# A change to a kernel

A Trainium2 kernel in raw Bass. Each change is traced through the code before it is run; then its result is given, and at the end why.

## The inputs

From the reference program:

~~~python
kernel_name = 'mk_prb_d1_jaxref_r8_1775c2'
~~~

The reference program's inputs, by name, type and shape:

~~~text
L0_attn_hidden_states: float32 [8, 256, 128]
L0_attn_Wq: float32 [128, 128]
L0_attn_Wf: float32 [128, 128]
L0_attn_Wi: float32 [128, 128]
L0_attn_g_weight: float32 [128]
L0_attn_Wo: float32 [128, 128]
L0_ffn_centroids: float32 [8, 128]
L0_ffn_Wp: float32 [128, 128]
L0_ffn_bp: float32 [128]
L0_ffn_W1: float32 [8, 128, 512]
L0_ffn_b1: float32 [8, 512]
L0_ffn_W2: float32 [8, 512, 128]
L0_ffn_b2: float32 [8, 128]
~~~

## The kernel

This version passes the check below. Parts that the changes do not touch are left out, as marked.

~~~python
from contextlib import ExitStack
import numpy as np
import concourse.bass as bass
from concourse import mybir
F32 = mybir.dt.float32
F32R = mybir.dt.float32r
I32 = mybir.dt.int32
U32 = mybir.dt.uint32
ALU = mybir.AluOpType
ACT = mybir.ActivationFunctionType
AX = mybir.AxisListType
P = 128
def gla_and_routed_experts(
    nc: bass.Bass,
    x_in: bass.AP,
    wq_in: bass.AP,
    wf_in: bass.AP,
    wi_in: bass.AP,
    gw_in: bass.AP,
    wo_in: bass.AP,
    cent_in: bass.AP,
    wp_in: bass.AP,
# ... lines 23 to 28 left out
):
    BATCH, T, D = x_in.shape
    H = 8
    DK = D // H
    E, _, F = w1_in.shape
    N = BATCH * T
    NB = N // P
    GB = 2
    G = BATCH // GB
    GT = GB * T
    BPG = GT // P
    TOPK = 2
    TILES = (N * TOPK + E * (P - 1)) // P
    FC = F // P
    RING = 4
    BANK = 512
    TP = T + 2
    LN_EPS = RMS_EPS = 1e-5
    MAX_NORM, BALL_EPS, NORM_CAP = 0.95, 1e-7, 0.99
    ARG_MIN = float(np.float32(1.0) + np.float32(BALL_EPS))
    FAR = 1e30
    RSQRT_GUESS = float(0x5F3759DF)
    NEWTON = 3
    RMS_STEPS = 3 + 3 * NEWTON
    QUERIES_AT = 6
    RANK_AT = 12
    QSCALE = float(DK) ** -0.5
    assert D == P and GB == 2 and GT == BANK and F == BANK and TILES == 39 and DK * H == D
    ROWS_OUT = TOPK * N
    xs_dram = nc.dram_tensor("rows_by_expert", (TILES * P, D + 1), F32).ap()
    ys_dram = nc.dram_tensor("expert_rows_out", (ROWS_OUT, D), F32).ap()
    with ExitStack() as ctx:
        def sb(name, shape, dt=F32):
            return ctx.enter_context(nc.sbuf_tensor(name, shape, dt))
        def sem(name):
            return ctx.enter_context(nc.semaphore(name))
        pair = [ctx.enter_context(nc.psum_tensor(f"pair{i}", [P, GB, BANK], F32)) for i in range(2)]
        bank = [pair[i // 2][:, i % 2, :] for i in range(4)]
        bank += [ctx.enter_context(nc.psum_tensor(f"bank{i}", [P, BANK], F32)) for i in range(4, 8)]
        x_sb = sb("x_sb", [P, NB, D])
        xn = sb("xn", [P, NB, D + 1])
        xn_t = sb("xn_t", [P, G, GT])
        acc = x_sb
        stats = sb("stats", [P, NB, 6])
        mean_var = sb("mean_var", [P, NB, 2])
        var = sb("var", [P, NB])
# ... lines 75 to 87 left out
        b1 = sb("b1", [P, E, FC])
        b2 = sb("b2", [P, E, D])
        ident = sb("ident", [P, P])
        ones = sb("ones", [P, P])
        before = sb("before", [P, P])
        head_ones = sb("head_ones", [P, D])
# ... lines 94 to 110 left out
        o_t = sb("o_t", [P, GT])
        o_sq = sb("o_sq", [P, GT])
        rms = sb("rms", [P, 3, BPG])
        xp_t = sb("xp_t", [P, 2, GT])
# ... lines 115 to 145 left out
        xs_t = [sb(f"xs_t{i}", [P, P]) for i in range(2)]
        hg = [xn_t[:, i, :] for i in range(RING)]
        hb = [sb(f"hb{i}", [P, F]) for i in range(2)]
        yb = [sb(f"yb{i}", [P, D]) for i in range(RING)]
        y_rows = sb("y_rows", [P, TOPK, NB, D])
        spread_f = y_rows[:, 0, :, :]
# ... lines 152 to 174 left out
        s_dvh = sem("s_dvh")
        s_dvl = sem("s_dvl")
        s_gwo = sem("s_gwo")
        s_cp = sem("s_cp")
        s_cpt = sem("s_cpt")
        s_cpe = sem("s_cpe")
        s_route = sem("s_route")
        s_rank = sem("s_rank")
        s_pos = sem("s_pos")
        s_own = sem("s_own")
        s_sent = sem("s_sent")
        s_vb = sem("s_vb")
        s_again = sem("s_again")
        s_scan = sem("s_scan")
        s_qs = sem("s_qs")
        s_red = sem("s_red")
        s_qsum = sem("s_qsum")
        s_qv = sem("s_qv")
        s_ot = sem("s_ot")
        s_osq = sem("s_osq")
        s_att = sem("s_att")
        s_rms = sem("s_rms")
        s_acc = sem("s_acc")
        s_xs = [sem(f"s_xs{i}") for i in range(RING)]
        s_place = sem("s_place")
        s_w1 = sem("s_w1")
        s_b1t = sem("s_b1t")
        s_b1 = sem("s_b1")
        s_b1in = sem("s_b1in")
        s_ids = sem("s_ids")
        s_tr = sem("s_tr")
        s_xst = sem("s_xst")
        s_l1 = sem("s_l1")
        s_hb = sem("s_hb")
        s_hg = sem("s_hg")
        s_l2 = sem("s_l2")
        s_yb = sem("s_yb")
        s_ys = [sem(f"s_ys{i}") for i in range(RING)]
        s_yg = [sem(f"s_yg{g}") for g in range(G)]
        s_ysc = sem("s_ysc")
        s_ysum = sem("s_ysum")
# ... lines 216 to 219 left out
        LAG = 3
        ROUNDS = (TILES - LAG) // RING
# ... lines 222 to 225 left out
        def _(sp):
# ... lines 227 to 237 left out
            sp.dma_start(w2[:].rearrange("p e (c d) -> p e c d", c=FC),
                         w2_in.rearrange("e (c p) d -> p e c d", p=P)).then_inc(s_wexp, 16)
            sp.dma_start(b2[:].rearrange("p e f -> p (e f)"),
                         b2_in.rearrange("e f -> (e f)").partition_broadcast(P)).then_inc(s_wexp, 16)
            def load_rows(t, u):
                sp.dma_start(xs[u][:], xs_dram[bass.ds(t * P, P), :]).then_inc(s_xs[u], 16)
            sp.wait_ge(s_sent, 16 * TOPK * NB)
            for t in range(RING):
# ... lines 246 to 262 left out
            for g in range(G):
                if g < G - 1:
                    sp.wait_ge(s_fin, g + 1)
                else:
                    sp.wait_ge(s_acc, G)
                sp.dma_start(out_rows[:, g * BPG:(g + 1) * BPG, :], acc[:, g * BPG:(g + 1) * BPG, :]).then_inc(s_out, 16)
            sp.wait_ge(s_out, 16 * G)
        @block.gpsimd
        def _(pool):
            step = [0]
            def link(ins):
                step[0] += 1
                ins.then_inc(s_const, 1)
                pool.wait_ge(s_const, step[0])
            nc.gpsimd.memset(ones[:], 1.0).then_inc(s_const, 1)
            step[0] += 1
            link(nc.gpsimd.memset(ident[:], 0.0))
# ... lines 280 to 286 left out
            nc.gpsimd.memset(no_rows[:, D:D + 1].bitcast(I32), ROWS_OUT).then_inc(s_zero, 1)
            link(nc.gpsimd.affine_select(out=before[:], in_=ones[:], compare_op=ALU.is_gt, fill=0.0,
                                         base=0, pattern=[[1, P]], channel_multiplier=-1))
            link(nc.gpsimd.iota(iota_e[:], [[1, E]], base=0, channel_multiplier=0, allow_small_or_imprecise_dtypes=True))
            link(nc.gpsimd.iota(iota_e8[:], [[1, E]], base=E, channel_multiplier=0, allow_small_or_imprecise_dtypes=True))
            link(nc.gpsimd.iota(tile_row[:], [[P, TILES]], base=0, channel_multiplier=0, allow_small_or_imprecise_dtypes=True))
            link(nc.gpsimd.memset(not_first[:], 1.0))
            link(nc.gpsimd.memset(not_first[:, :, 0], 0.0))
            ho = head_ones[:].rearrange("p (h d) -> p h d", h=H)
            link(nc.gpsimd.affine_select(out=ho, in_=ones[:].rearrange("p (h d) -> p h d", h=H), compare_op=ALU.is_ge,
                                         fill=0.0, base=0, pattern=[[-DK, H], [0, DK]], channel_multiplier=1))
            link(nc.gpsimd.affine_select(out=ho, in_=ho, compare_op=ALU.is_ge,
# ... lines 299 to 316 left out
            for k in range(TOPK):
# ... lines 318 to 324 left out
                for n in range(NB):
                    nc.gpsimd.indirect_dma_start(
                        out=xs_dram, out_offset=bass.IndirectOffsetOnAxis(ap=pos[:, k, n:n + 1], axis=0),
                        in_=xn[:, n, :], in_offset=None).then_inc(s_sent, 16)
            last_row = pool.alloc_register("last_row")
            limit = pool.alloc_register("limit")
            pool.reg_mov(last_row, ROWS_OUT - 1)
            def return_rows(t, u):
                pool.wait_ge(s_yb, t + 1)
                pool.reg_add(limit, last_row, 0)
                nc.gpsimd.indirect_dma_start(
                    out=ys_dram, out_offset=bass.IndirectOffsetOnAxis(ap=place_y[u][:, 0:1], axis=0),
                    in_=yb[u][:], in_offset=None, bounds_check=pool.snap(limit, min_val=0, max_val=ROWS_OUT - 1), oob_is_err=False).then_inc(s_ys[u], 16)
            with pool.Fori(0, ROUNDS) as i:
                for u in range(RING):
                    return_rows(RING * i + u, u)
            for t in range(RING * ROUNDS, TILES):
                return_rows(t, t % RING)
            pool.wait_ge(s_acc, G - 1)
            for g in range(G):
                ns = slice(g * BPG, (g + 1) * BPG)
# ... lines 346 to 349 left out
        IDENT, EDGES, CONSTS = 3, 7, 19
        TURN_BANK = (0, 1, 2, 3)
        PP_BANK = (6,) * G
        I_F_Q_BANKS = ((3, 4, 5),) + ((6, 6, 6),) * (G - 1)
        @block.scalar
        def _(act):
# ... lines 356 to 360 left out
            def channel_major(g):
                act.wait_ge(s_xtp, g + 1)
                nc.scalar.copy(xn_t[:, g, :], bank[TURN_BANK[g]][:]).then_inc(s_xnt, 1)
            def routing_projection(g):
                act.wait_ge(s_wproj, 16 * 5)
                act.wait_ge(s_pp, g + 1)
                if g >= 2:
                    act.wait_ge(s_rp, g - 1)
                nc.scalar.activation(xp_t[:, g % 2], bank[PP_BANK[g]][:], ACT.Identity, bias=bp[:, 0:1])
                nc.scalar.activation(xp_sq[:, g % 2], bank[PP_BANK[g]][:], ACT.Square, bias=bp[:, 0:1]).then_inc(s_xp, 1)
# ... lines 371 to 393 left out
            def attention(g):
                act.wait_ge(s_ot, g + 1)
                nc.scalar.activation(o_sq[:], o_t[:], ACT.Square).then_inc(s_osq, 1)
            def turn(s, u):
                act.wait_ge(s_tr, s + 1)
                nc.scalar.copy(xs_t[u % 2][:], bank[4 + u % 2][:, 0:P]).then_inc(s_xst, 1)
            def gelu(t, u):
                act.wait_ge(s_hb, t + 1)
                nc.scalar.activation(hg[u], hb[u % 2][:], ACT.Gelu).then_inc(s_hg, 1)
            for g in range(1, G):
                routing_projection(g)
# ... lines 405 to 415 left out
            def steps(i):
                for u in range(RING):
                    s = RING * i + LAG + u
                    act.wait_ge(s_l1, s - 1)
                    turn(s, (LAG + u) % RING)
                    if not isinstance(s, int) or s > 4:
                        act.wait_ge(s_l2, s - 4)
                    gelu(s - 1, (LAG + u - 1) % RING)
# ... lines 424 to 428 left out
            for g in range(G):
                act.wait_ge(s_yg[g], 16 * TOPK)
                for k in range(TOPK):
                    for n in range(g * BPG, (g + 1) * BPG):
                        last = nc.scalar.activation(y_rows[:, k, n, :], y_rows[:, k, n, :], ACT.Copy, scale=weight[:, k, n:n + 1])
                last.then_inc(s_ysc, 1)
            attention(G - 1)
        @block.tensor
        def _(pe):
            pe.wait_ge(s_const, IDENT)
            def turn_group(g):
                pe.wait_ge(s_xn, g + 1)
                for j in range(BPG):
                    last = nc.tensor.transpose(bank[TURN_BANK[g]][:, j * P:(j + 1) * P], xn[:, g * BPG + j, 0:D], ident[:])
                last.then_inc(s_xtp, 1)
            def distances(g):
                pe.wait_ge(s_xp, g + 1)
                for j in range(BPG):
                    c = (g * BPG + j) * 2 * E
                    nc.tensor.matmul(bank[7][:, c:c + E], xp_t[:, g % 2, j * P:(j + 1) * P], cp_t[:], start=True, stop=True)
                    last = nc.tensor.matmul(bank[7][:, c + E:c + E + 1], xp_sq[:, g % 2, j * P:(j + 1) * P],
                                            ones[:, 0:1], start=True, stop=True)
                last.then_inc(s_rp, 1)
            turn_group(0)
            pe.wait_ge(s_wproj, 16 * 5)
            pe.wait_ge(s_xnt, 1)
            for w, b, done in zip((wi, wf, wq), I_F_Q_BANKS[0], (s_ip, s_fp, s_qp)):
                nc.tensor.matmul(bank[b][:], w[:], xn_t[:, 0, :], start=True, stop=True).then_inc(done, 1)
            nc.tensor.matmul(bank[PP_BANK[0]][:], wp[:], xn_t[:, 0, :], start=True, stop=True).then_inc(s_pp, 1)
            pe.wait_ge(s_cp, 1)
            nc.tensor.transpose(bank[7][:, 0:E], cent_p[:], ident[0:E, 0:E]).then_inc(s_cpe, 1)
            pe.wait_ge(s_cpt, 1)
            nc.tensor.matmul(bank[7][:, E:2 * E], ones[:], cp_sq[:], start=True, stop=True).then_inc(s_cpe, 1)
            pe.wait_ge(s_b1in, 16)
            nc.tensor.transpose(bank[7][:, 2 * E:2 * E + E * FC], b1_rows[:], ident[0:E * FC, 0:E * FC]).then_inc(s_b1t, 1)
            turn_group(1)
            turn_group(2)
            pe.wait_ge(s_v, 1)
            turn_group(3)
            def projections():
                pe.wait_ge(s_b1, 1)
                distances(0)
                for g in range(1, G):
                    pe.wait_ge(s_xp, g)
                    nc.tensor.matmul(bank[PP_BANK[g]][:], wp[:], xn_t[:, g, :], start=True, stop=True).then_inc(s_pp, 1)
                    yield
                    distances(g)
                for g in range(1, G):
                    for w, b, done, used, n in zip((wi, wf, wq), I_F_Q_BANKS[g], (s_ip, s_fp, s_qp), (s_q, s_v, s_gate), (g, g + 1, g + 1)):
                        pe.wait_ge(used, n)
                        nc.tensor.matmul(bank[b][:], w[:], xn_t[:, g, :], start=True, stop=True).then_inc(done, 1)
                        yield
            def ranks():
                pe.wait_ge(s_route, 1)
                pe.wait_ge(s_qv, 1)
                chosen = r_big[9][:].rearrange("p n e -> p (n e)")
                nc.tensor.matmul(bank[5][:, 0:NB * E], before[:], chosen, start=True, stop=True)
                nc.tensor.matmul(bank[5][:, NB * E:2 * NB * E], ones[:], chosen, start=True, stop=True).then_inc(s_rank, 1)
            def spread_v(g, j, done=s_vb):
                for b in range(GB):
                    rows = [d[:, bass.ds(g * GB + b, 1), :].rearrange("p o t -> p (o t)") for d in (dv_hi, dv_lo)]
                    ps = bank[2 * (j % 2) + b][:, BANK - TP:BANK] if b == 0 else bank[2 * (j % 2) + b][:, 0:TP]
                    nc.tensor.matmul(ps, spread[:, j, :], rows[0], start=True, stop=False)
                    last = nc.tensor.matmul(ps, spread[:, j, :], rows[1], start=False, stop=True)
                last.then_inc(done, 1)
            def project():
                for j in range(BPG):
                    nc.tensor.matmul(bank[6][:, j:j + 1], o_sq[:, j * P:(j + 1) * P], ones[:, 0:1], start=True, stop=True)
                for j in range(BPG):
                    last = nc.tensor.matmul(bank[7][:, j * D:(j + 1) * D], o_t[:, j * P:(j + 1) * P], gwo[:],
                                            start=True, stop=True)
                last.then_inc(s_att, 1)
            later = projections()
            def attention(g, first, last):
                if first:
                    pe.wait_ge(s_q, 1)
                nc.tensor.matmul(bank[5][:], head_ones[:], q_t[:, bass.ds(g, 1), :].rearrange("p o t -> p (o t)"),
                                 start=True, stop=True).then_inc(s_qsum, 1)
                for j in range(DK):
                    if j + 3 < DK or not last:
                        if first and j + 3 == DK:
                            pe.wait_ge(s_dvl, G)
                        pe.wait_ge(s_scan, g * DK + j + 2)
                        if j + 3 < DK:
                            spread_v(g, j + 3)
                        else:
                            spread_v(g + 1, j + 3 - DK)
                    pe.wait_ge(s_qs, g * DK + j + 1)
                    if j == 0 and not first:
                        pe.wait_ge(s_ot, g)
                    nc.tensor.matmul(bank[4][:], gather[:, j, :], qstate[:, j % 2], start=(j == 0),
                                     stop=(j == DK - 1)).then_inc(s_red, 1)
                    if j == 1 and not first and not last:
                        pe.wait_ge(s_osq, g)
                        project()
                    if first:
                        next(later, None)
                    if j == RANK_AT and first:
                        ranks()
            pe.wait_ge(s_const, CONSTS)
            pe.wait_ge(s_xnt, G)
            pe.wait_ge(s_gate, 1)
            pe.wait_ge(s_dvl, 1)
            spread_v(0, 0)
            spread_v(0, 1)
            pe.wait_ge(s_scan, 1)
            spread_v(0, 2)
            attention(0, True, False)
            pe.wait_ge(s_pos, 1)
            pe.wait_ge(s_q, G)
            pe.wait_ge(s_gwo, 1)
            with pe.Fori(1, G - 1) as g:
                attention(g, False, False)
            def turn(s, u):
                nc.tensor.transpose(bank[4 + u % 2][:, 0:P], xs[u][:, 0:D], ident[:]).then_inc(s_tr, 1)
            def layer1(t, u):
                pe.wait_ge(s_xst, t + 1)
                pe.wait_ge(s_w1, t + 1)
                for c in range(FC):
                    last = nc.tensor.matmul(bank[2 + u % 2][:, c * P:(c + 1) * P], w1_now[u % 2][:, c * P:(c + 1) * P],
                                            xs_t[u % 2][:], start=True, stop=True)
                last.then_inc(s_l1, 1)
            def layer2(t, u, e):
                pe.wait_ge(s_hg, t + 1)
                for c in range(FC):
                    last = nc.tensor.matmul(bank[6 + u % 2][:, 0:D], hg[u][:, c * P:(c + 1) * P],
                                            w2[:, bass.ds(e, 1), c * D:(c + 1) * D].rearrange("p o f -> p (o f)"),
                                            start=(c == 0), stop=(c == FC - 1))
                last.then_inc(s_l2, 1)
            def experts(t, n):
                regs = [pe.alloc_register(f"expert_{k}_{next(serial)}") for k in range(n)]
                pe.load(regs, own[0:1, bass.ds(t, n)])
                return [pe.snap(r, min_val=0, max_val=E - 1) for r in regs]
            pe.wait_ge(s_wexp, 48)
            pe.wait_ge(s_own, 1)
            pe.wait_ge(s_ot, G - 1)
            for t in range(2):
                pe.wait_ge(s_xs[t], 16)
                turn(t, t)
            pe.wait_ge(s_osq, G - 1)
            project()
            layer1(0, 0)
            pe.wait_ge(s_xst, 1)
            pe.wait_ge(s_xs[2], 16)
            turn(2, 2)
            layer1(1, 1)
            def steps(i):
                ex = experts(RING * i, RING)
                for u in range(RING):
                    s = RING * i + LAG + u
                    a, b, c = (LAG + u) % RING, (LAG + u - 1) % RING, u
                    pe.wait_ge(s_xs[a], 16 * (i + (LAG + u) // RING + 1))
                    pe.wait_ge(s_xst, s - 1)
                    turn(s, a)
                    pe.wait_ge(s_hb, s - 2)
                    layer1(s - 1, b)
                    if not isinstance(s, int) or s > 4:
                        pe.wait_ge(s_yb, s - 4)
                    layer2(s - 3, c, ex[u])
            pe.wait_ge(s_acc, G - 1)
            steps(0)
            with pe.Fori(1, ROUNDS) as i:
                steps(i)
            ex = experts(TILES - 3, 3)
            pe.wait_ge(s_hb, TILES - 2)
            layer1(TILES - 1, (TILES - 1) % RING)
            for t in range(TILES - 3, TILES):
                pe.wait_ge(s_yb, t - 1)
                layer2(t, t % RING, ex[t - TILES + 3])
            pe.wait_ge(s_yb, TILES)
            spread_v(G - 1, 1, s_again)
            attention(G - 1, False, True)
            pe.wait_ge(s_osq, G)
            project()
        @block.vector
        def _(dve):
            chain = [0]
            def link(ins):
                chain[0] += 1
                ins.then_inc(s_dve, 1)
                dve.wait_ge(s_dve, chain[0])
            V = nc.vector
            def rsqrt(y, x, t):
                yield V.tensor_scalar(t.bitcast(I32), x.bitcast(I32), 1, None, ALU.logical_shift_right)
                yield V.tensor_scalar(y.bitcast(I32), t.bitcast(I32), -1.0, RSQRT_GUESS, ALU.mult, ALU.add)
                for _ in range(NEWTON):
                    yield V.tensor_tensor(t, y, y, ALU.mult)
                    yield V.scalar_tensor_tensor(out=t, in0=t, scalar=-0.5, in1=x, op0=ALU.mult, op1=ALU.mult)
                    yield V.scalar_tensor_tensor(out=y, in0=t, scalar=1.5, in1=y, op0=ALU.add, op1=ALU.mult)
            def layernorm(first, last, between):
                for g in range(first, last):
                    dve.wait_ge(s_x[g], 16)
                    for n in range(g * BPG, (g + 1) * BPG):
                        ins = V.bn_stats(stats[:, n, :], x_sb[:, n, :])
                        if n < last * BPG - 1:
                            next(between, None)
                ns = slice(first * BPG, last * BPG)
                link(ins)
                for n in range(first * BPG, last * BPG):
                    ins = V.bn_aggr(mean_var[:, n, :], stats[:, n, :])
                link(ins)
                link(V.tensor_scalar(var[:, ns], mean_var[:, ns, 1], LN_EPS, None, ALU.add))
                for ins in rsqrt(rstd[:, ns], var[:, ns], halves[:, ns]):
                    n = settled(ins)
                    next(between, None)
                    dve.wait_ge(s_dve, n)
                for g in range(first, last):
                    for n in range(g * BPG, (g + 1) * BPG):
                        ins = V.tensor_scalar(xn[:, n, 0:D], x_sb[:, n, :], mean_var[:, n, 0:1], rstd[:, n:n + 1],
                                              ALU.subtract, ALU.mult)
                    ins.then_inc(s_xn, 1)
                for _ in between:
                    pass
            def settled(ins):
                chain[0] += 1
                ins.then_inc(s_dve, 1)
                return chain[0]
            def centroids():
# ... lines 647 to 659 left out
                dve.wait_ge(s_dve, n)
                V.tensor_scalar(cent_p[:], cent[:], cent_s[:, 3:4], None, ALU.mult).then_inc(s_cp, 1)
                yield
                yield
# ... lines 664 to 673 left out
                dve.wait_ge(s_b1t, 1)
                n = settled(V.tensor_scalar(c_n2[:], bank[7][:, E:2 * E], NORM_CAP, None, ALU.min))
                yield
                dve.wait_ge(s_dve, n)
# ... lines 678 to 680 left out
            def queries(g):
                dve.wait_ge(s_sigq, g + 1)
                V.scalar_tensor_tensor(out=q_t[:, g, :], in0=bank[I_F_Q_BANKS[g][2]][:], scalar=QSCALE, in1=sig_q[:, g % 2],
                                       op0=ALU.mult, op1=ALU.mult).then_inc(s_q, 1)
# ... lines 685 to 687 left out
            def tok(i):
                return r_tok[i][:].unsqueeze(2).to_broadcast([P, NB, E])
            def exp(a):
                return a[:].unsqueeze(1).to_broadcast([P, NB, E])
            def routing():
# ... lines 693 to 713 left out
                dve.wait_ge(s_dve, n)
                n = settled(V.tensor_scalar(r_tok[5][:], r_tok[4][:], NORM_CAP, None, ALU.min))
                yield
                dve.wait_ge(s_dve, n)
# ... lines 718 to 726 left out
                dve.wait_ge(s_dve, n)
                n = settled(V.tensor_scalar(r_big[4][:], r_big[3][:], BALL_EPS, None, ALU.add))
                yield
                dve.wait_ge(s_dve, n)
# ... lines 731 to 739 left out
                dve.wait_ge(s_dve, n)
                hot = (r_big[7], r_big[8])
                arg = r_big[0]
                for k in range(TOPK):
                    n = settled(V.tensor_reduce(m12[:, k, :], arg[:], AX.X, ALU.min))
                    yield
                    dve.wait_ge(s_dve, n)
                    n = settled(V.tensor_tensor(r_big[2][:], arg[:], m12[:, k, :].unsqueeze(2).to_broadcast([P, NB, E]), ALU.is_equal))
                    yield
                    dve.wait_ge(s_dve, n)
                    n = settled(V.scalar_tensor_tensor(out=r_big[3][:], in0=r_big[2][:], scalar=-float(E), in1=exp(iota_e8),
                                                op0=ALU.mult, op1=ALU.add))
                    yield
                    dve.wait_ge(s_dve, n)
                    n = settled(V.tensor_reduce(r_tok[7][:], r_big[3][:], AX.X, ALU.min))
                    yield
                    dve.wait_ge(s_dve, n)
                    n = settled(V.tensor_tensor(hot[k][:], exp(iota_e), tok(7), ALU.is_equal))
                    yield
                    dve.wait_ge(s_dve, n)
                    if k == 0:
                        n = settled(V.scalar_tensor_tensor(out=r_big[1][:], in0=hot[0][:], scalar=FAR, in1=arg[:], op0=ALU.mult, op1=ALU.add))
                        yield
                        dve.wait_ge(s_dve, n)
                        arg = r_big[1]
                V.tensor_tensor(r_big[9][:], hot[0][:], hot[1][:], ALU.add).then_inc(s_route, 1)
                n = settled(V.tensor_scalar(u_a[:], m12[:], 1.0, None, ALU.subtract))
                yield
                dve.wait_ge(s_dve, n)
                n = settled(V.scalar_tensor_tensor(out=u_b[:], in0=m12[:], scalar=1.0, in1=u_a[:], op0=ALU.add, op1=ALU.mult))
                yield
                dve.wait_ge(s_dve, n)
                for ins in rsqrt(u_a[:], u_b[:], u_c[:]):
                    n = settled(ins)
                    yield
                    dve.wait_ge(s_dve, n)
                n = settled(V.tensor_tensor(u_c[:], u_a[:], u_b[:], ALU.mult))
                yield
                dve.wait_ge(s_dve, n)
                n = settled(V.tensor_tensor(u_b[:], u_c[:], m12[:], ALU.add))
                yield
                dve.wait_ge(s_dve, n)
                n = settled(V.reciprocal(u_a[:, 1, :], u_b[:, 1, :]))
                yield
                dve.wait_ge(s_dve, n)
                n = settled(V.tensor_tensor(r_tok[0][:], u_b[:, 0, :], u_a[:, 1, :], ALU.mult))
                yield
                dve.wait_ge(s_dve, n)
                n = settled(V.tensor_scalar(r_tok[1][:], r_tok[0][:], 1.0, None, ALU.add))
                yield
                dve.wait_ge(s_dve, n)
                n = settled(V.reciprocal(weight[:, 0, :], r_tok[1][:]))
                yield
                dve.wait_ge(s_dve, n)
                n = settled(V.tensor_tensor(weight[:, 1, :], r_tok[0][:], weight[:, 0, :], ALU.mult))
                yield
                dve.wait_ge(s_dve, n)
                dve.wait_ge(s_rank, 1)
                rank = bank[5][:, 0:NB * E].rearrange("p (n e) -> p e n", e=E)
                total = bank[5][:, NB * E:2 * NB * E].rearrange("p (n e) -> p e n", e=E)
                n = settled(V.tensor_copy(tot[:], total))
                yield
                dve.wait_ge(s_dve, n)
                n = settled(V.tensor_tensor_scan(inc[:].rearrange("p e n -> p (e n)"), not_first[:].rearrange("p e n -> p (e n)"),
                                          tot[:].rearrange("p e n -> p (e n)"), 0.0, ALU.mult, ALU.add))
                yield
                dve.wait_ge(s_dve, n)
                V.tensor_tensor(exc[:], inc[:], tot[:], ALU.subtract)
                n = settled(V.tensor_scalar(cnt_i[:, 0, :], inc[:, :, NB - 1], float(P - 1), None, ALU.add))
                yield
                dve.wait_ge(s_dve, n)
                SH = P.bit_length() - 1
                n = settled(V.tensor_scalar(cnt_i[:, 1, :], cnt_i[:, 0, :], SH, SH, ALU.logical_shift_right, ALU.logical_shift_left))
                yield
                dve.wait_ge(s_dve, n)
                n = settled(V.tensor_copy(pad_f[:, 0, :], cnt_i[:, 1, :]))
                yield
                dve.wait_ge(s_dve, n)
                n = settled(V.tensor_tensor_scan(pad_f[:, 1, :], ones[:, 0:E], pad_f[:, 0, :], 0.0, ALU.mult, ALU.add))
                yield
                dve.wait_ge(s_dve, n)
# ... lines 821 to 829 left out
                for k in range(TOPK):
                    n = settled(V.tensor_tensor(r_big[2][:], hot[k][:], inc[:].rearrange("p e n -> p n e"), ALU.mult))
                    yield
                    dve.wait_ge(s_dve, n)
# ... lines 834 to 843 left out
                dve.wait_ge(s_dve, n)
                n = settled(V.tensor_scalar(own_s[:, 1, :], own_s[:, 0, :], float(E - 1), None, ALU.min))
                yield
                dve.wait_ge(s_dve, n)
                V.tensor_copy(own[:, 0:TILES], own_s[:, 1, :]).then_inc(s_own, 1)
            def scans(g, j):
                n = g * DK + j
                dve.wait_ge(s_vb, n + 1)
                if not isinstance(n, int) or n >= 4:
                    dve.wait_ge(s_qs, n - 3)
                V.tensor_tensor_scan(state[:, j % 4].rearrange("p b t -> p (b t)"),
                                     gate[:, bass.ds(g * GB, GB), :].rearrange("p b t -> p (b t)"),
                                     pair[j % 2][:].rearrange("p b t -> p (b t)")[:, BANK - TP:BANK + TP], 0.0, ALU.mult, ALU.add).then_inc(s_scan, 1)
            def times_q(g, j):
                n = g * DK + j
                dve.wait_ge(s_scan, n + 1)
                if not isinstance(n, int) or n >= 2:
                    dve.wait_ge(s_red, n - 1)
                V.tensor_tensor(qstate[:, j % 2].rearrange("p (b t) -> p b t", b=GB), state[:, j % 4, :, 1:T + 1],
                                q_t[:, bass.ds(g, 1), :].rearrange("p o (b t) -> p (o b) t", b=GB),
                                ALU.mult).then_inc(s_qs, 1)
            def finish(g):
                done = RMS_STEPS * g
                dve.wait_ge(s_att, g + 1)
                V.tensor_scalar(rms[:, 0, :], bank[6][:, 0:BPG], 1.0 / D, RMS_EPS, ALU.mult, ALU.add).then_inc(s_rms, 1)
                yield
                dve.wait_ge(s_rms, done + 1)
                for k, ins in enumerate(rsqrt(rms[:, 1, :], rms[:, 0, :], rms[:, 2, :])):
                    ins.then_inc(s_rms, 1)
                    yield
                    dve.wait_ge(s_rms, done + k + 2)
                for j in range(BPG):
                    n = bass.ds(g * BPG + j, 1)
                    ins = V.scalar_tensor_tensor(out=acc[:, n, :].rearrange("p o d -> p (o d)"), in0=bank[7][:, j * D:(j + 1) * D],
                                                 scalar=rms[:, 1, j:j + 1], in1=x_sb[:, n, :].rearrange("p o d -> p (o d)"),
                                                 op0=ALU.mult, op1=ALU.add)
                ins.then_inc(s_acc, 1)
            def attention(g, first, last, between, start, each):
                for j in range(DK):
                    if j + 1 < DK:
                        scans(g, j + 1)
                    elif not last:
                        if first:
                            dve.wait_ge(s_gate, G)
                        scans(g + 1, 0)
                    if j >= start:
                        for _ in range(each):
                            next(between, None)
                    times_q(g, j)
                    if first and j % 3 == 0 and QUERIES_AT <= j < QUERIES_AT + 3 * (G - 1):
                        queries((j - QUERIES_AT) // 3 + 1)
                    if j >= start:
                        for _ in range(each):
                            next(between, None)
                    if j == 1:
                        dve.wait_ge(s_qsum, g + 1)
                        V.tensor_tensor(q_v[:].rearrange("p (b t) -> p b t", b=GB), bank[5][:].rearrange("p (b t) -> p b t", b=GB),
                                        v_t[:, bass.ds(g * GB, GB), 2:T + 2], ALU.mult).then_inc(s_qv, 1)
                for _ in between:
                    pass
                dve.wait_ge(s_red, (g + 1) * DK)
                dve.wait_ge(s_qv, g + 1)
                V.tensor_tensor(o_t[:], bank[4][:], q_v[:], ALU.add).then_inc(s_ot, 1)
            dve.wait_ge(s_gate, 1)
            scans(0, 0)
            attention(0, True, False, routing(), 4, 3)
            with dve.Fori(1, G - 1) as g:
                attention(g, False, False, finish(g - 1), 2, 1)
            def take_weights(t, u, e):
                V.tensor_copy(w1_now[u % 2][:], w1[:, bass.ds(e, 1), :].rearrange("p o f -> p (o f)")).then_inc(s_w1, 1)
            def take_places(t, u):
                V.tensor_copy(place[u][:], xs[u][:, D:D + 1].bitcast(U32)).then_inc(s_place, 1)
            def bias1(t, u, e):
                dve.wait_ge(s_l1, t + 1)
                V.tensor_tensor(hb[u % 2][:].rearrange("p (c t) -> p c t", c=FC), bank[2 + u % 2][:].rearrange("p (c t) -> p c t", c=FC),
                                b1[:, bass.ds(e, 1), :].rearrange("p o c -> p (o c)").unsqueeze(2).to_broadcast([P, FC, P]),
                                ALU.add).then_inc(s_hb, 1)
            def bias2(t, u, e):
                dve.wait_ge(s_place, t + 1)
                V.tensor_copy(place_y[u][:], place[u][:])
                dve.wait_ge(s_l2, t + 1)
                V.tensor_tensor(yb[u][:], bank[6 + u % 2][:, 0:D], b2[:, bass.ds(e, 1), :].rearrange("p o f -> p (o f)"), ALU.add).then_inc(s_yb, 1)
            def experts(t, n):
                regs = [dve.alloc_register(f"expert_{k}_{next(serial)}") for k in range(n)]
                dve.load(regs, own[0:1, bass.ds(t, n)])
                return [dve.snap(r, min_val=0, max_val=E - 1) for r in regs]
            dve.wait_ge(s_wexp, 48)
            dve.wait_ge(s_own, 1)
            ex = experts(0, 3)
            take_weights(0, 0, ex[0])
            take_weights(1, 1, ex[1])
            for t in range(3):
                dve.wait_ge(s_xs[t], 16)
                take_places(t, t)
            for _ in finish(G - 2):
                pass
            bias1(0, 0, ex[0])
            take_weights(2, 2, ex[2])
            bias1(1, 1, ex[1])
            def steps(i):
                ex = experts(RING * i, RING + LAG)
                for u in range(RING):
                    s = RING * i + LAG + u
                    a, b, c = (LAG + u) % RING, (LAG + u - 1) % RING, u
                    dve.wait_ge(s_l1, s - 1)
                    take_weights(s, a, ex[u + LAG])
                    dve.wait_ge(s_hg, s - 2)
                    bias1(s - 1, b, ex[u + LAG - 1])
                    dve.wait_ge(s_xs[a], 16 * (i + (LAG + u) // RING + 1))
                    if not isinstance(s, int) or s > 3:
                        dve.wait_ge(s_yb, s - 3)
                    take_places(s, a)
                    if not isinstance(i, int):
                        dve.wait_ge(s_ys[c], 16 * i)
                    bias2(s - 3, c, ex[u])
            steps(0)
            with dve.Fori(1, ROUNDS) as i:
                steps(i)
            ex = experts(TILES - 3, 3)
            dve.wait_ge(s_hg, TILES - 2)
            bias1(TILES - 1, (TILES - 1) % RING, ex[2])
            for t in range(TILES - 3, TILES):
                dve.wait_ge(s_ys[t % RING], 16 * (t // RING))
                bias2(t, t % RING, ex[t - TILES + 3])
            dve.wait_ge(s_again, 1)
            attention(G - 1, False, True, iter(()), DK, 0)
            dve.wait_ge(s_fin, G)
            for _ in finish(G - 1):
                pass
_INS = ["L0_attn_hidden_states", "L0_attn_Wq", "L0_attn_Wf", "L0_attn_Wi", "L0_attn_g_weight", "L0_attn_Wo",
        "L0_ffn_centroids", "L0_ffn_Wp", "L0_ffn_bp", "L0_ffn_W1", "L0_ffn_b1", "L0_ffn_W2", "L0_ffn_b2"]
def kernel(**inputs):
    import numpy as _np
    import concourse.bacc as _bacc
    from concourse import mybir as _mybir
    from concourse.bass_utils import run_bass_kernel_spmd as _run
    nc = _bacc.Bacc("TRN2", target_bir_lowering=False, num_devices=1)
    arrays, args = {}, []
    for name in _INS:
        a = _np.ascontiguousarray(inputs[name])
        arrays[f"in_{name}_dram"] = a
        args.append(nc.dram_tensor(f"in_{name}_dram", a.shape, _mybir.dt.from_np(a.dtype), kind="ExternalInput").ap())
    shape = inputs["L0_attn_hidden_states"].shape
    args.append(nc.dram_tensor("out_0_dram", shape, _mybir.dt.float32, kind="ExternalOutput").ap())
    gla_and_routed_experts(nc, *args)
# ... lines 989 to 991 left out
~~~

## The check

Each version is built for the chip and then run in the instruction-level simulator with its race detector on. The run must end, and the outputs must be finite and agree with the reference within bounds. A version can fail by a data race, a semaphore race, a deadlock, NaN or inf, wrong values, a read of memory that it has not written, or a refusal by the build. The simulator fills memory that was never written with NaN and refuses most reads of bytes that still belong to an earlier tile.

## Change 1, to the kernel above

~~~diff
--- before.py
+++ after.py
@@ -51,7 +51,7 @@
     NEWTON = 3
     RMS_STEPS = 3 + 3 * NEWTON
     QUERIES_AT = 6
-    RANK_AT = 12
+    RANK_AT = 10
     QSCALE = float(DK) ** -0.5
     assert D == P and GB == 2 and GT == BANK and F == BANK and TILES == 39 and DK * H == D
     ROWS_OUT = TOPK * N
@@ -192,6 +192,7 @@
         s_qv = sem("s_qv")
         s_ot = sem("s_ot")
         s_osq = sem("s_osq")
+        s_ms = sem("s_ms")
         s_att = sem("s_att")
         s_rms = sem("s_rms")
         s_acc = sem("s_acc")
@@ -493,7 +494,8 @@
                 last.then_inc(done, 1)
             def project():
                 for j in range(BPG):
-                    nc.tensor.matmul(bank[6][:, j:j + 1], o_sq[:, j * P:(j + 1) * P], ones[:, 0:1], start=True, stop=True)
+                    last = nc.tensor.matmul(bank[6][:, j:j + 1], o_sq[:, j * P:(j + 1) * P], ones[:, 0:1], start=True, stop=True)
+                last.then_inc(s_ms, 1)
                 for j in range(BPG):
                     last = nc.tensor.matmul(bank[7][:, j * D:(j + 1) * D], o_t[:, j * P:(j + 1) * P], gwo[:],
                                             start=True, stop=True)
@@ -551,7 +553,7 @@
             def layer2(t, u, e):
                 pe.wait_ge(s_hg, t + 1)
                 for c in range(FC):
-                    last = nc.tensor.matmul(bank[6 + u % 2][:, 0:D], hg[u][:, c * P:(c + 1) * P],
+                    last = nc.tensor.matmul(bank[u % 2][:, 0:D], hg[u][:, c * P:(c + 1) * P],
                                             w2[:, bass.ds(e, 1), c * D:(c + 1) * D].rearrange("p o f -> p (o f)"),
                                             start=(c == 0), stop=(c == FC - 1))
                 last.then_inc(s_l2, 1)
@@ -565,13 +567,13 @@
             for t in range(2):
                 pe.wait_ge(s_xs[t], 16)
                 turn(t, t)
-            pe.wait_ge(s_osq, G - 1)
-            project()
             layer1(0, 0)
             pe.wait_ge(s_xst, 1)
             pe.wait_ge(s_xs[2], 16)
             turn(2, 2)
             layer1(1, 1)
+            pe.wait_ge(s_osq, G - 1)
+            project()
             def steps(i):
                 ex = experts(RING * i, RING)
                 for u in range(RING):
@@ -585,7 +587,6 @@
                     if not isinstance(s, int) or s > 4:
                         pe.wait_ge(s_yb, s - 4)
                     layer2(s - 3, c, ex[u])
-            pe.wait_ge(s_acc, G - 1)
             steps(0)
             with pe.Fori(1, ROUNDS) as i:
                 steps(i)
@@ -596,7 +597,9 @@
                 pe.wait_ge(s_yb, t - 1)
                 layer2(t, t % RING, ex[t - TILES + 3])
             pe.wait_ge(s_yb, TILES)
+            pe.wait_ge(s_acc, G - 1)
             spread_v(G - 1, 1, s_again)
+            spread_v(G - 1, 2, s_again)
             attention(G - 1, False, True)
             pe.wait_ge(s_osq, G)
             project()
@@ -763,6 +766,18 @@
                         dve.wait_ge(s_dve, n)
                         arg = r_big[1]
                 V.tensor_tensor(r_big[9][:], hot[0][:], hot[1][:], ALU.add).then_inc(s_route, 1)
+                sides = [weights(), places(hot)]
+                for _ in range(8):
+                    next(sides[0])
+                    yield
+                while sides:
+                    for side in list(sides):
+                        try:
+                            next(side)
+                            yield
+                        except StopIteration:
+                            sides.remove(side)
+            def weights():
                 n = settled(V.tensor_scalar(u_a[:], m12[:], 1.0, None, ALU.subtract))
                 yield
                 dve.wait_ge(s_dve, n)
@@ -794,6 +809,7 @@
                 n = settled(V.tensor_tensor(weight[:, 1, :], r_tok[0][:], weight[:, 0, :], ALU.mult))
                 yield
                 dve.wait_ge(s_dve, n)
+            def places(hot):
                 dve.wait_ge(s_rank, 1)
                 rank = bank[5][:, 0:NB * E].rearrange("p (n e) -> p e n", e=E)
                 total = bank[5][:, NB * E:2 * NB * E].rearrange("p (n e) -> p e n", e=E)
@@ -864,7 +880,7 @@
                                 ALU.mult).then_inc(s_qs, 1)
             def finish(g):
                 done = RMS_STEPS * g
-                dve.wait_ge(s_att, g + 1)
+                dve.wait_ge(s_ms, g + 1)
                 V.tensor_scalar(rms[:, 0, :], bank[6][:, 0:BPG], 1.0 / D, RMS_EPS, ALU.mult, ALU.add).then_inc(s_rms, 1)
                 yield
                 dve.wait_ge(s_rms, done + 1)
@@ -872,6 +888,7 @@
                     ins.then_inc(s_rms, 1)
                     yield
                     dve.wait_ge(s_rms, done + k + 2)
+                dve.wait_ge(s_att, g + 1)
                 for j in range(BPG):
                     n = bass.ds(g * BPG + j, 1)
                     ins = V.scalar_tensor_tensor(out=acc[:, n, :].rearrange("p o d -> p (o d)"), in0=bank[7][:, j * D:(j + 1) * D],
@@ -922,7 +939,7 @@
                 dve.wait_ge(s_place, t + 1)
                 V.tensor_copy(place_y[u][:], place[u][:])
                 dve.wait_ge(s_l2, t + 1)
-                V.tensor_tensor(yb[u][:], bank[6 + u % 2][:, 0:D], b2[:, bass.ds(e, 1), :].rearrange("p o f -> p (o f)"), ALU.add).then_inc(s_yb, 1)
+                V.tensor_tensor(yb[u][:], bank[u % 2][:, 0:D], b2[:, bass.ds(e, 1), :].rearrange("p o f -> p (o f)"), ALU.add).then_inc(s_yb, 1)
             def experts(t, n):
                 regs = [dve.alloc_register(f"expert_{k}_{next(serial)}") for k in range(n)]
                 dve.load(regs, own[0:1, bass.ds(t, n)])
@@ -935,27 +952,33 @@
             for t in range(3):
                 dve.wait_ge(s_xs[t], 16)
                 take_places(t, t)
-            for _ in finish(G - 2):
-                pass
             bias1(0, 0, ex[0])
             take_weights(2, 2, ex[2])
             bias1(1, 1, ex[1])
+            last_finish = finish(G - 2)
+            def between(i):
+                if isinstance(i, int):
+                    next(last_finish, None)
             def steps(i):
                 ex = experts(RING * i, RING + LAG)
                 for u in range(RING):
                     s = RING * i + LAG + u
                     a, b, c = (LAG + u) % RING, (LAG + u - 1) % RING, u
                     dve.wait_ge(s_l1, s - 1)
+                    between(i)
                     take_weights(s, a, ex[u + LAG])
+                    between(i)
                     dve.wait_ge(s_hg, s - 2)
                     bias1(s - 1, b, ex[u + LAG - 1])
                     dve.wait_ge(s_xs[a], 16 * (i + (LAG + u) // RING + 1))
                     if not isinstance(s, int) or s > 3:
                         dve.wait_ge(s_yb, s - 3)
+                    between(i)
                     take_places(s, a)
                     if not isinstance(i, int):
                         dve.wait_ge(s_ys[c], 16 * i)
                     bias2(s - 3, c, ex[u])
+                    between(i)
             steps(0)
             with dve.Fori(1, ROUNDS) as i:
                 steps(i)
@@ -965,7 +988,7 @@
             for t in range(TILES - 3, TILES):
                 dve.wait_ge(s_ys[t % RING], 16 * (t // RING))
                 bias2(t, t % RING, ex[t - TILES + 3])
-            dve.wait_ge(s_again, 1)
+            dve.wait_ge(s_again, 2)
             attention(G - 1, False, True, iter(()), DK, 0)
             dve.wait_ge(s_fin, G)
             for _ in finish(G - 1):
~~~

### Trace

**Step 1, hunks in order.**
- RANK_AT 12 to 10: `ranks()` on PE runs two trips earlier in attention(0). Bank 5, s_route, s_qv, s_rank.
- New semaphore s_ms.
- `project()`: the last bank 6 matmul increments s_ms; s_att still follows bank 7.
- `layer2` writes bank[u % 2] (0, 1) in place of 6, 7.
- `project()` for group G-2 moves below `layer1(1, 1)`.
- The PE wait on s_acc G-1 moves from before `steps(0)` to after the tiles; `spread_v(G - 1, 2, s_again)` is added.
- `routing()` is split: `weights()` and `places(hot)` are interleaved after eight steps of weights.
- `finish`: first wait is s_ms; s_att is awaited before bank 7 is read.
- `bias2` reads bank[u % 2].
- `finish(G - 2)` is spread over `steps(0)` by `between(i)`.
- DVE waits s_again 2.

Constants: GT=512, GB=2 give T=256, TP=258; D=128, H=8 give DK=16; TURN_BANK has four entries, so G=4.

**Step 2, does RANK_AT=10 with the new interleave deadlock on s_rank?** `ranks()` at PE j=10 follows `pe.wait_ge(s_qs, 11)` and `pe.wait_ge(s_scan, 12)`. DVE gives both by times_q(10). DVE takes six routing steps per j from j=4, three before times_q, so 36+3=39 steps precede times_q(10). Let R be the step that emits s_route. Steps R to R+7 are weights 1 to 8, R+8 is weights 9, and R+9 is the first of places, which waits s_rank. Safety needs R+9 ≥ 40, so R ≥ 31.

Part of routing's head is left out, but the passing version bounds R. There weights yielded 20 times (2+11+7), so s_rank was awaited at step R+20, while PE j=12 needed times_q(12), after 48+3=51 steps. It did not hang, so R+20 ≥ 52 and R ≥ 32. The new condition holds.

**Step 3, the opposite side: can PE block too early on s_route?** While PE stands at j=10, spreads up to 13 exist and s_red reaches 11. DVE can run scans(13) and times_q(12) in j=12. `queries(3)` at j=12 needs the q projection of group 3, which is the 12th `next(later)`, at PE j=11, not yet reached. So s_route must come within 51 steps.

The printed loop adds 6+5 yields before it. The hidden stretches total about 40 lines at three or four lines per instruction; with one rsqrt of 11 yields, R is near 37, and a second would leave it in the forties. That is an estimate, but it falls under 51. The 11th `next(later)` at j=10 waits `s_v` 4, whose producer is left out; i3 needs s_q 3, from queries(2) at DVE j=9, and that is reached.

**Step 4, bank 5.** `ranks()` waits s_qv 1, so q_v has read the qsum. The next bank 5 write is attention(1)'s qsum, behind `pe.wait_ge(s_pos, 1)`. The s_pos increment is in a left-out line; positions are a product of the ranks, and the order of that code within places is unchanged.

**Step 5, do weights and places clobber each other?** Weights touches u_a, u_b, u_c, m12, r_tok[0], r_tok[1], weight. Places, as printed, writes tot, inc, exc, cnt_i, pad_f, r_big[2], own_s, own. No overlap is printed; some lines of places are left out. Each generator has its own `n`, and `settled` returns the absolute count, so each wait still covers its own producer even with the other's increments between. `hot` is passed; both functions are bound before attention(0) consumes routing. StopIteration removes a side, and its trailing wait or own copy has then been emitted. `for _ in between` drains the rest.

**Step 6, layer2 in banks 0 and 1: who still owns them?** In attention(G-2) PE issued spreads (G-1, 0), (G-1, 1), (G-1, 2) at j=13, 14, 15. The last, in banks 0 and 1, waited s_scan 2·16+17=49, which is scans(3, 0). So no DVE read is pending when layer2(0) writes. The waiting (G-1, 2) data is destroyed.

Is it rebuilt? `spread_v(G - 1, 2, s_again)` rewrites bank 0 columns 254:512 and bank 1 columns 0:258 with start=True, the full span of the scan. DVE waits s_again 2 before attention(G-1), whose j=0 runs scans(3, 1) and j=1 scans(3, 2). PE's spread (3, 3) waits s_scan 50 and (3, 4) waits 51, so neither overwrites unread data. Both s_again increments come from PE matmuls, which the Trainium skill says complete in program order.

**Step 7, layer2 double buffering.** Tile t=s-3 uses bank t%2, last used by t-2=s-5. `pe.wait_ge(s_yb, s - 4)` covers tiles to s-5. First trips t=0 and 1 need none. Middle t=10: s=13, s_yb 9 covers tile 8. Tail t=38: s_yb 37 covers tile 36. RING is even, so u%2 equals t%2. bias2 reads the same index after s_l2 t+1. Layer1 keeps 2 and 3, turn 4 and 5: no collision. The rebuilding spreads follow s_yb 39, after bias1 and bias2 of all tiles on DVE's FIFO.

**Step 8, the moved project and removed s_acc wait.** `project()` for group 2 writes banks 6 and 7. finish(1) read them before s_ot 3, which PE awaits. After this, nothing writes 6 or 7 until the last project, now behind `pe.wait_ge(s_acc, G - 1)`. So reads by finish(2) in steps(0) are undisturbed. o_t and o_sq remain until group 3, which DVE starts after s_again.

Can it deadlock? PE needs s_w1 2 for layer1(1), given before finish. DVE's first `between` waits s_ms 3, from project, which only needs s_osq 3 from ACT after s_ot 3. PE's steps(0) then needs s_hb 1, and DVE issued bias1(0), bias1(1) earlier. No cycle.

**Step 9, finish drained in time?** It has 1+11 yields, so 13 `next` calls finish it. `between` runs 4×4=16 times in steps(0); the 13th is u=3's first. In the Fori, i is no int, so nothing is emitted. s_rms starts at 12·2=24. s_acc 3 is produced before PE, pool or SP needs it.

**Step 10, s_ms.** It is incremented by the eighth-or-last bank 6 matmul (BPG=4, the fourth), and DVE reads bank 6 while PE writes bank 7: different banks, which do not collide. Bank 7 is read only after s_att g+1. The loop count per group is one for each semaphore. The next project in the loop waits s_osq, hence s_ot, which follows the drained finish.

**Step 11, weighing.** The riskiest access is layer2 over the pending spread in banks 0 and 1, closed by the second s_again spread and `dve.wait_ge(s_again, 2)`. The tightest schedule, s_rank against times_q(10), closes by the count in step 2. Left-out lines of routing leave a small remainder of doubt. The forecast is that the version passes.

Verdict before the run: it passes the check (chance of passing: 87 in 100).

### Result

The version passed the check.

## Why change 1 passed

A near version deadlocked:

~~~text
DeadlockException: Deadlock detected!
simulate(): machine quiescent with 47 timeline(s) still parked — deadlock:
  core 0 I-1967: parked on SemWait { wait: SyncWait { sync_type: semaphore, id: 133, ant_name: Some("s_rank"), wait_mode: sem_ge_imm, wait_value: Some(1), wait_reg: None }, receive_overhead_ns: 7 }
  core 0 I-220: parked on SemWait { wait: SyncWait { sync_type: semaphore, id: 126, ant_name: Some("s_dvh"), wait_mode: sem_ge_imm, wait_value: Some(4), wait_reg: None }, receive_overhead_ns: 35 }
[cut]
~~~

From that version to this one:

~~~diff
--- before.py
+++ after.py
@@ -52,5 +52,5 @@
     RMS_STEPS = 3 + 3 * NEWTON
     QUERIES_AT = 6
-    RANK_AT = 12
+    RANK_AT = 10
     QSCALE = float(DK) ** -0.5
     assert D == P and GB == 2 and GT == BANK and F == BANK and TILES == 39 and DK * H == D
@@ -768,4 +768,7 @@
                 V.tensor_tensor(r_big[9][:], hot[0][:], hot[1][:], ALU.add).then_inc(s_route, 1)
                 sides = [weights(), places(hot)]
+                for _ in range(8):
+                    next(sides[0])
+                    yield
                 while sides:
                     for side in list(sides):
~~~

The easiest break was DVE blocking on s_rank before issuing the products PE needs to reach `ranks()`. PE calls it at `j == RANK_AT`, after `pe.wait_ge(s_qs, g * DK + j + 1)`; DVE's queue is FIFO.

Let R be the routing step that emits s_route together with the first weights instruction. In the near version places came next, so its `dve.wait_ge(s_rank, 1)` stood at step R+1, while `ranks()` at j=12 needed times_q(12), which follows 8·6+3 = 51 steps. The message shows a wait on s_rank 1 parked for ever. PE's own wait is cut, but likely it stood before `ranks()`, short of an s_qs increment queued behind that park. That gives R at most 50.

Now `for _ in range(8):` puts the wait at R+9, and `RANK_AT = 10` needs only times_q(10), after 6·6+3 = 39 steps. The original pass, with s_rank at R+20 and j=12, implies R at least 32, so the wait comes at step 41 or later. No run with either hunk alone is shown.

The deciding rule is in the code: an engine may not wait for a result whose producer needs work queued later on that same engine.

On a chip. No chip run of this version is shown, and a pass in the simulator leaves that open.

The trace in hindsight. The forecast was right. Step 2 decided it: R+20 ≥ 52 from the original kernel gives R ≥ 32, and R+9 ≥ 40 needs only 31; both recount correctly. Step 10's "eighth-or-last" is a slip, since `project()` has four bank 6 matmuls, as the step's own bracket says.

Step 3's bound of 51 for s_route holds, but its R "near 37" was a guess over left-out routing lines. The near run likely settles it: a park at s_rank needs R ≤ 50. Steps 4 and 5 also leaned on left-out lines, the s_pos increment and part of places; the pass agrees with both in the simulator. Step 6's second s_again spread and step 9's 13 of 16 `next` calls recount correctly.

To carry over. When a cross-engine wait is moved inside work interleaved on a FIFO engine, count that engine's steps up to the wait and check that everything the producer needs from that engine is issued earlier. A passing or deadlocked variant can bound a count whose lines are not visible.
